# A change to a kernel

A Trainium2 kernel in raw Bass. Each change is traced through the code before it is run; then its result is given, and at the end why.

## The inputs

From the reference program:

~~~python
kernel_name = 'mk_flamingo_gated_d1_seqx_r8_3654a6'
~~~

The reference program's inputs, by name, type and shape:

~~~text
x: float32 [8, 128, 256]
ctx_2048: float32 [8, 128, 256]
g_xattn: float32 [1]
g_ffn: float32 [1]
L0_xattn_w: float32 [256]
L0_xattn_u: float32 [256]
L0_ffn_SU_ug: float32 [256]
L0_ffn_SU_dp: float32 [1024]
L0_ffn_Wscale_ug: float32 [2048]
L0_ffn_Wscale_dp: float32 [256]
L0_ffn_W_up: float32 [1024, 256]
L0_ffn_W_gate: float32 [1024, 256]
L0_ffn_W_down: float32 [256, 1024]
~~~

## The kernel

This version passes the check below.

~~~python
from contextlib import ExitStack
import concourse.bass as bass
from concourse import mybir
F32 = mybir.dt.float32
F32R = mybir.dt.float32r
ALU = mybir.AluOpType
ACT = mybir.ActivationFunctionType
P = 128
NB = 8
C = 256
INTER = 1024
CT = C // P
JT = INTER // P
GB = 2
NG = NB // GB
GT = GB * P
PAD = P + 1
SLOTS = NG * JT
EPS = 1e-5
C_MAX, C_MIN = 56.0, -50.0
M_NEG, M_POS = 0.45, 0.05
SCALE_UG = C ** -0.5
SCALE_DP = INTER ** -0.5
V_W, V_U, V_SUG, V_SDP, V_SUP, V_SGATE, V_SOUT = 0, 2, 4, 6, 14, 22, 30
NV = 32
NBANKS = 4
LAG = 5
RING = 4
PE_STAGES = {
    -1: [("keys", 0), ("values", 0), ("w", 0), ("w", 1), ("w_rest", 1), ("w", 2), ("w", 3), ("w_rest", 3), ("y", 0), ("keys", 1), ("w", 4), ("w", 5),
         ("w_rest", 5), ("turn", 0), ("fwht", 0), ("w", 6), ("w", 7), ("w_rest", 7)],
    0: [("values", 1)],
    2: [("d", 0), ("d", 1)], 3: [("keys", 2), ("values", 2), ("d", 2), ("d", 3)], 4: [("y", 1), ("m", 0), ("m", 1)], 5: [("m", 2), ("m", 3)],
    6: [("turn", 1)], 7: [("fwht", 1)],
    10: [("keys", 3), ("values", 3)], 11: [("y", 2)], 14: [("turn", 2)], 15: [("fwht", 2)],
    18: [("y", 3)], 20: [("turn", 3)], 22: [("fwht", 3)]}
ACT_STAGES = {
    -1: [("setup", 0), ("keys", 0), ("log_table", 0), ("w_hi", 0), ("recip", 0), ("w_hi", 1), ("w_lo", 1), ("w_hi", 2), ("w_hi", 3), ("w_lo", 3),
         ("keys", 1), ("silu_table", 0), ("w_hi", 4), ("w_hi", 5), ("w_lo", 5), ("turn", 0), ("fwht", 0), ("w_hi", 6), ("w_hi", 7), ("w_lo", 7)],
    1: [("scale", 1)],
    2: [("d_hi", 0), ("d_hi", 1)], 3: [("exp_block", (1, 2)), ("d_hi", 2), ("d_hi", 3)], 4: [("m_hi", 0), ("m_hi", 1)], 5: [("m_hi", 2), ("m_hi", 3)],
    6: [("turn", 1)], 7: [("fwht", 1)],
    10: [("exp_block", (2, 3))], 14: [("turn", 2)], 15: [("fwht", 2)],
    17: [("exp_block", (3, None))], 20: [("turn", 3)], 22: [("fwht", 3)]}
DVE_STAGES = {
    -1: [("stats1", 0), ("norm1", 0), ("setup", 0), ("scan_a", 0), ("mix_den", 0), ("av", 0), ("scan_av", 0), ("mix_num", 0), ("quotient", 0),
         ("w_lo", 0), ("residual", 0), ("norm2", 0), ("stats1", 1), ("norm1", 1), ("w_lo", 2), ("turn", 0), ("w_lo", 4), ("fwht", 0), ("w_lo", 6)],
    0: [("av", 1)], 1: [("fly", 0), ("fly", 1)], 2: [("fly", 2), ("scan_a", 1), ("mix_den", 1), ("d_lo", 0), ("d_lo", 1)],
    3: [("scan_av", 1), ("mix_num", 1), ("stats1", 2), ("norm1", 2), ("d_lo", 2), ("d_lo", 3)], 4: [("quotient", 1), ("m_lo", 0), ("m_lo", 1)],
    5: [("residual", 1), ("m_lo", 2), ("m_lo", 3), ("norm2", 1)], 6: [("turn", 1)], 7: [("av", 2), ("fwht", 1)],
    8: [("scan_a", 2), ("mix_den", 2)], 9: [("stats1", 3), ("norm1", 3)], 10: [("scan_av", 2), ("mix_num", 2)], 11: [("quotient", 2)],
    12: [("residual", 2)], 13: [("norm2", 2)], 14: [("av", 3), ("turn", 2)], 15: [("fwht", 2), ("scan_a", 3), ("mix_den", 3)],
    16: [("scan_av", 3), ("mix_num", 3)], 18: [("quotient", 3)], 19: [("residual", 3), ("norm2", 3)], 20: [("turn", 3)], 22: [("fwht", 3)]}
POOL_STAGES = {
    -1: [("rstd1", 0), ("setup", 0), ("error", 0), ("rstd2", 0), ("scale", 0), ("fly", 0), ("rstd1", 1), ("fly", 1), ("fly", 2)],
    2: [("rstd1", 2)], 3: [("error", 1)], 4: [("rstd2", 1)], 9: [("rstd1", 3)], 10: [("error", 2)], 11: [("rstd2", 2)],
    17: [("error", 3)], 18: [("rstd2", 3)]}
def stages(table):
    return [item for q in range(-1, SLOTS) for item in table.get(q, [])]
ORDER = []
for q in range(-1, SLOTS):
    if q >= 0:
        ORDER.append(("up", q))
    ORDER += [item for item in PE_STAGES.get(q, []) if item[0] in ("w", "d", "m")]
INDEX = {item: n for n, item in enumerate(ORDER)}
KZ_FILLS = [item for item in stages(PE_STAGES) if item[0] in ("keys", "turn")]
VX_FILLS = [item for item in stages(PE_STAGES) if item[0] in ("values", "fwht")]
HI_ON_ACT = [(name[0], n) for name, n in stages(ACT_STAGES) if name.endswith("_hi")]
LO_ON_ACT = [(name[0], n) for name, n in stages(ACT_STAGES) if name.endswith("_lo")]
LO_ON_DVE = [(name[0], n) for name, n in stages(DVE_STAGES) if name.endswith("_lo")]
def build(nc, x, ctx, vecs, gates, consts, steps, w_up, w_gate, w_down, out):
    with ExitStack() as stack:
        def sb(name, shape, dt=F32):
            return stack.enter_context(nc.sbuf_tensor(name, shape, dt))
        def bank(name):
            return stack.enter_context(nc.psum_tensor(name, [P, 512], F32))
        def sem(name):
            return stack.enter_context(nc.semaphore(name))
        X = sb("X", [P, NB, C])
        V = sb("V", [P, NB, C])
        VR = sb("VR", [NV, P])
        VT = sb("VT", [P, NV])
        GATE = sb("GATE", [P, 2])
        TG = sb("TG", [P, 2])
        HI = sb("HI", [P, 2 * P])
        HP = sb("HP", [P, P], F32R)
        HN = sb("HN", [P, P], F32R)
        NI = sb("NI", [P, P], F32R)
        STEP = sb("STEP", [P, CT, GT])
        STEPR = sb("STEPR", [P, CT, GT], F32R)
        NEGW = sb("NEGW", [CT, P])
        WPLUS = sb("WPLUS", [P, P], F32R)
        DEC = sb("DEC", [P, CT])
        NHALF = sb("NHALF", [P, GB])
        SUMU = sb("SUMU", [P, CT])
        CUR = sb("CUR", [P, CT])
        RATIO = sb("RATIO", [P, CT])
        MPOS = sb("MPOS", [P, CT])
        NEGM = sb("NEGM", [P, CT])
        D = sb("D", [P, CT, GB, PAD])
        ALPHA = sb("ALPHA", [P, JT])
        OUTS = sb("OUTS", [P, CT])
        WN = sb("WN", [P, 2, JT, C])
        WTH = sb("WTH", [P, 2, JT, CT, P], F32R)
        WTL = sb("WTL", [P, 2, JT, CT, P], F32R)
        DN = sb("DN", [P, CT, JT, P])
        DB = sb("DB", [P, CT, JT, P])
        DTH = sb("DTH", [P, JT, C], F32R)
        DTL = sb("DTL", [P, JT, C], F32R)
        MH = sb("MH", [P, JT, C], F32R)
        ML = sb("ML", [P, JT, C], F32R)
        BS1, BS2 = (sb(n, [P, GB, 6]) for n in ("BS1", "BS2"))
        MV1, MV2 = (sb(n, [P, GB, 2]) for n in ("MV1", "MV2"))
        VE1, VE2, RS1, RS2 = (sb(n, [P, GB]) for n in ("VE1", "VE2", "RS1", "RS2"))
        XHAT = sb("XHAT", [P, GB, C])
        Z = sb("Z", [P, GB, C])
        EA = sb("EA", [P, NG, CT, GB, PAD])
        EV = sb("EV", [P, NG, CT, GB, PAD])
        SQ = sb("SQ", [P, CT, GB, PAD])
        SP_ = sb("SP_", [P, CT, GB, PAD])
        NUM, DEN, LND, R0, ERR, Y0, Y = (sb(n, [P, CT, GB, P]) for n in ("NUM", "DEN", "LND", "R0", "ERR", "Y0", "Y"))
        ZH = sb("ZH", [P, CT, GT], F32R)
        ZL = sb("ZL", [P, CT, GT], F32R)
        FH = sb("FH", [P, 2, CT, GT], F32R)
        FL = sb("FL", [P, 2, CT, GT], F32R)
        S = sb("S", [P, RING, GT])
        H = sb("H", [P, RING, GT])
        HH = sb("HH", [P, JT, GT], F32R)
        HL = sb("HL", [P, JT, GT], F32R)
        UG = [bank(f"UG{i}") for i in range(NBANKS)]
        OD = bank("OD")
        KZ = bank("KZ")
        VX = bank("VX")
        YB = bank("YB")
        IDENT = HI[:, P:2 * P]
        x_in = [sem(f"x{i}_in") for i in range(3)]
        ctx_in = [sem(f"ctx{i}_in") for i in range(3)]
        const_in, vec_in, step_in, gate_in, stored = (sem(n) for n in ("const_in", "vec_in", "step_in", "gate_in", "stored"))
        w_in = {(m, h): sem(f"w{m}{h}_in") for m in range(2) for h in range(2)}
        wd_in = [sem(f"wd{t}_in") for t in range(CT)]
        step_clear, plus_clear, pads, d_clear, half = (sem(n) for n in ("step_clear", "plus_clear", "pads", "d_clear", "half"))
        vecs_turned, vecs_kept, tanh_gate, decay_ready, c_ready, m_ready, ratio_ready, decay_set = (sem(n) for n in (
            "vecs_turned", "vecs_kept", "tanh_gate", "decay_ready", "c_ready", "m_ready", "ratio_ready", "decay_set"))
        consts_r, wplus, steps_r, alpha, outs = (sem(n) for n in ("consts_r", "wplus", "steps_r", "alpha", "outs"))
        bank_full, rest_full = sem("bank_full"), sem("rest_full")
        bank_hi, lo_on_act, bank_read = sem("bank_hi"), sem("lo_on_act"), sem("bank_read")
        wd_scaled = [sem(f"wd{t}_scaled") for t in range(CT)]
        fly_pool, fly_dve = sem("fly_pool"), sem("fly_dve")
        stats1, mv1, ve1, rstd1, xhat, k_turned, v_turned, a_ready, av_ready = (sem(n) for n in (
            "stats1", "mv1", "ve1", "rstd1", "xhat", "k_turned", "v_turned", "a_ready", "av_ready"))
        scanned, mixed, ln_ready, r0_ready, err_ready, y0_ready, y_ready, y_turned = (sem(n) for n in (
            "scanned", "mixed", "ln_ready", "r0_ready", "err_ready", "y0_ready", "y_ready", "y_turned"))
        x1_ready, stats2, mv2, ve2, rstd2, z_ready, z_turned, z_hi, z_lo, f_full, f_hi, f_lo = (sem(n) for n in (
            "x1_ready", "stats2", "mv2", "ve2", "rstd2", "z_ready", "z_turned", "z_hi", "z_lo", "f_full", "f_hi", "f_lo"))
        silu_ready, h_ready, h_hi, h_lo, down_full, out_ready = (sem(n) for n in (
            "silu_ready", "h_ready", "h_hi", "h_lo", "down_full", "out_ready"))
        x_v = x.rearrange("b p c -> p b c")
        ctx_v = ctx.rearrange("b p c -> p b c")
        out_v = out.rearrange("b p c -> p b c")
        def fill(item):
            return UG[INDEX[item] % NBANKS]
        def wait_lo(eng, item):
            if item in LO_ON_ACT:
                eng.wait_ge(lo_on_act, LO_ON_ACT.index(item) + 1)
            else:
                eng.wait_ge(bank_read, LO_ON_DVE.index(item) + 1)
        def wait_bank_free(eng, item):
            n = INDEX[item] - NBANKS
            if n >= 0:
                last = ORDER[n]
                if last[0] == "up":
                    eng.wait_ge(h_ready, last[1] + 1)
                else:
                    wait_lo(eng, last)
        def n_hi(item):
            return HI_ON_ACT.index(item) + 1
        def parts(item):
            kind, n = item
            if kind == "w":
                m, j = n % 2, 2 * (n // 2)
                return [t[:, m, j:j + 2, :, :].rearrange("p j t q -> p (j t q)") for t in (WTH, WTL)]
            return [t[:, 2 * n:2 * n + 2, :].rearrange("p j c -> p (j c)") for t in ((DTH, DTL) if kind == "d" else (MH, ML))]
        def fly(eng, t, done, step):
            src, dst = (DN, DB) if step % 2 == 0 else (DB, DN)
            s, d = (a[:, t, :, :].rearrange("p (n two h) q -> p n two (h q)", two=2, h=1 << step) for a in (src, dst))
            if step == 0:
                eng.wait_ge(wd_scaled[t], 1)
            else:
                eng.wait_ge(done, 2 * step)
            eng.tensor_tensor(d[:, :, 0, :], s[:, :, 0, :], s[:, :, 1, :], ALU.add).then_inc(done, 1)
            eng.tensor_tensor(d[:, :, 1, :], s[:, :, 0, :], s[:, :, 1, :], ALU.subtract).then_inc(done, 1)
        def arrival(g):
            return min(g, 2)
        block = stack.enter_context(nc.Block())
        @block.sync
        def _(sp):
            def load_x(i):
                b = slice(GB * i, GB * (i + 1) if i < 2 else NB)
                sp.dma_start(X[:, b, :], x_v[:, b, :]).then_inc(x_in[i], 16)
            def load_ctx(i):
                b = slice(GB * i, GB * (i + 1) if i < 2 else NB)
                sp.dma_start(V[:, b, :], ctx_v[:, b, :]).then_inc(ctx_in[i], 16)
            load_x(0)
            sp.dma_start(VR[:, :], vecs).then_inc(vec_in, 16)
            sp.dma_start(HI[:, :], consts).then_inc(const_in, 16)
            sp.wait_ge(step_clear, 1)
            for r in (0, 32):
                sp.dma_start(STEP[r:r + CT, :, :].rearrange("p t n -> p (t n)"), steps).then_inc(step_in, 16)
            load_ctx(0)
            sp.dma_start(GATE[:, :], gates).then_inc(gate_in, 16)
            for h in range(2):
                if h:
                    load_x(1)
                    load_ctx(1)
                for m, w in enumerate((w_gate, w_up)):
                    j = slice(h * JT // 2, (h + 1) * JT // 2)
                    sp.dma_start(WN[:, m, j, :], w.rearrange("(t p) c -> p t c", p=P)[:, j, :]).then_inc(w_in[m, h], 16)
            for t in range(CT):
                sp.dma_start(DN[:, t, :, :], w_down.rearrange("(t p) (j q) -> p t j q", p=P, q=P)[:, t, :, :]).then_inc(wd_in[t], 16)
            load_x(2)
            load_ctx(2)
            for g in range(NG):
                sp.wait_ge(out_ready, g + 1)
                sp.dma_start(out_v[:, GB * g:GB * (g + 1), :], X[:, GB * g:GB * (g + 1), :]).then_inc(stored, 16)
            sp.wait_ge(stored, 16 * NG)
        @block.gpsimd
        def _(pool):
            pool.memset(STEP[:, :, :], 0.0).then_inc(step_clear, 1)
            pool.memset(WPLUS[:, :].bitcast(F32), 0.0).then_inc(plus_clear, 1)
            pool.memset(NHALF[:, :], -0.5).then_inc(half, 1)
            pool.memset(D[:, :, :, :], 0.0).then_inc(d_clear, 1)
            pool.memset(EA[:, :, :, :, 0:1], 0.0).then_inc(pads, 1)
            pool.memset(EV[:, :, :, :, 0:1], 0.0).then_inc(pads, 1)
            def stage(name, g):
                if name == "setup":
                    pool.wait_ge(d_clear, 1)
                    pool.wait_ge(decay_ready, 2)
                    for t in range(CT):
                        pool.tensor_scalar(D[:, t, :, 1:PAD], D[:, t, :, 1:PAD], 1.0, DEC[:, t:t + 1], ALU.mult, ALU.add).then_inc(decay_set, 1)
                    pool.wait_ge(tanh_gate, 2)
                    pool.tensor_scalar(OUTS[:, :], VT[:, V_SOUT:V_SOUT + CT], TG[:, 1:2], 1.0, ALU.mult, ALU.mult).then_inc(outs, 1)
                    pool.tensor_scalar(ALPHA[:, :], VT[:, V_SUP:V_SUP + JT], SCALE_DP, 1.0, ALU.mult, ALU.mult).then_inc(alpha, 1)
                    pool.wait_ge(alpha, 1)
                    pool.tensor_tensor(ALPHA[:, :], ALPHA[:, :], VT[:, V_SDP:V_SDP + JT], ALU.mult).then_inc(alpha, 1)
                elif name in ("rstd1", "rstd2"):
                    ve, VE, rstd, RS = (ve1, VE1, rstd1, RS1) if name == "rstd1" else (ve2, VE2, rstd2, RS2)
                    pool.wait_ge(half, 1)
                    pool.wait_ge(ve, g + 1)
                    pool.tensor_tensor(RS[:, :], VE[:, :], NHALF[:, :], ALU.pow).then_inc(rstd, 1)
                elif name == "error":
                    pool.wait_ge(r0_ready, g + 1)
                    pool.tensor_tensor(ERR[:, :, :, :], DEN[:, :, :, :], R0[:, :, :, :], ALU.mult).then_inc(err_ready, 1)
                elif name == "scale":
                    pool.wait_ge(outs, 1)
                    pool.wait_ge(wd_in[g], 16)
                    pool.tensor_scalar(DN[:, g, :, :], DN[:, g, :, :], OUTS[:, g:g + 1], 1.0, ALU.mult, ALU.mult).then_inc(wd_scaled[g], 1)
                elif name == "fly":
                    fly(pool, 0, fly_pool, g)
            for q in range(-1, SLOTS):
                if q >= 0:
                    pool.wait_ge(h_hi, q + 1)
                    pool.tensor_tensor(HL[:, q % JT, :], H[:, q % RING, :], HH[:, q % JT, :].bitcast(F32), ALU.subtract).then_inc(h_lo, 1)
                for name, g in POOL_STAGES.get(q, []):
                    stage(name, g)
        @block.scalar
        def _(act):
            def keys(g):
                act.wait_ge(k_turned, g + 1)
                if g == 0:
                    act.wait_ge(m_ready, 2)
                    act.wait_ge(pads, 1)
                for t in range(CT):
                    i = act.activation(EA[:, g, t, :, 1:PAD], KZ[:, t * GT:(t + 1) * GT].rearrange("p (b q) -> p b q", b=GB),
                                       ACT.Exp, bias=NEGM[:, t:t + 1])
                i.then_inc(a_ready, 1)
            def reciprocal(g):
                act.wait_ge(mixed, 2 * g + 1)
                act.activation(LND[:, :, :, :], DEN[:, :, :, :], ACT.Ln).then_inc(ln_ready, 1)
                act.wait_ge(ln_ready, g + 1)
                act.activation(R0[:, :, :, :], LND[:, :, :, :], ACT.Exp, scale=-1.0).then_inc(r0_ready, 1)
            def stage(name, g):
                if name == "setup":
                    act.preload_act_table_set("exp_and_others")
                    act.wait_ge(const_in, 16)
                    act.activation(HP[:, :], HI[:, 0:P], ACT.Copy).then_inc(consts_r, 1)
                    act.activation(HN[:, :], HI[:, 0:P], ACT.Copy, scale=-1.0).then_inc(consts_r, 1)
                    act.activation(NI[:, :], IDENT, ACT.Copy, scale=-1.0).then_inc(consts_r, 1)
                    act.wait_ge(decay_ready, 1)
                    act.activation(DEC[:, :], DEC[:, :], ACT.Exp).then_inc(decay_ready, 1)
                    act.wait_ge(gate_in, 16)
                    act.activation(TG[:, 0:1], GATE[:, 0:1], ACT.Tanh, scale=-1.0).then_inc(tanh_gate, 1)
                    act.activation(TG[:, 1:2], GATE[:, 1:2], ACT.Tanh).then_inc(tanh_gate, 1)
                    act.wait_ge(c_ready, 3)
                    act.activation(RATIO[:, :], CUR[:, :], ACT.Exp).then_inc(ratio_ready, 1)
                elif name == "keys":
                    keys(g)
                elif name == "recip":
                    reciprocal(g)
                elif name == "log_table":
                    act.preload_act_table_set("natural_log_exp_and_others")
                elif name == "silu_table":
                    act.preload_act_table_set("silu_and_others")
                elif name == "exp_block":
                    act.preload_act_table_set("natural_log_exp_and_others")
                    reciprocal(g[0])
                    if g[1] is not None:
                        keys(g[1])
                    act.preload_act_table_set("silu_and_others")
                elif name == "scale":
                    act.wait_ge(outs, 1)
                    act.wait_ge(wd_in[g], 16)
                    act.activation(DN[:, g, :, :], DN[:, g, :, :], ACT.Copy, scale=OUTS[:, g:g + 1]).then_inc(wd_scaled[g], 1)
                elif name.endswith("_hi"):
                    item = (name[0], g)
                    act.wait_ge(bank_full, INDEX[item] + 1)
                    act.activation(parts(item)[0], fill(item)[:, :], ACT.Copy).then_inc(bank_hi, 1)
                elif name.endswith("_lo"):
                    item = (name[0], g)
                    act.wait_ge(rest_full, LO_ON_ACT.index(item) + 1)
                    act.activation(parts(item)[1], fill(item)[:, :], ACT.Copy).then_inc(lo_on_act, 1)
                elif name == "turn":
                    act.wait_ge(z_turned, g + 1)
                    for t in range(CT):
                        act.activation(ZH[:, t, :], KZ[:, t * GT:(t + 1) * GT], ACT.Copy, scale=VT[:, V_SUG + t:V_SUG + t + 1]).then_inc(z_hi, 1)
                elif name == "fwht":
                    act.wait_ge(f_full, g + 1)
                    act.activation(FH[:, g % 2, :, :], VX[:, :].rearrange("p (t n) -> p t n", t=CT), ACT.Copy, scale=SCALE_UG).then_inc(f_hi, 1)
            def hi(q):
                act.wait_ge(h_ready, q + 1)
                act.activation(HH[:, q % JT, :], H[:, q % RING, :], ACT.Copy).then_inc(h_hi, 1)
            def gate(q):
                j = q % JT
                act.wait_ge(bank_full, INDEX["up", q] + 1)
                act.activation(S[:, q % RING, :], fill(("up", q))[:, 0:GT], ACT.Silu, scale=VT[:, V_SGATE + j:V_SGATE + j + 1]).then_inc(silu_ready, 1)
                if q:
                    hi(q - 1)
            for q in range(-1, SLOTS):
                if q >= 0:
                    gate(q)
                for name, g in ACT_STAGES.get(q, []):
                    stage(name, g)
            hi(SLOTS - 1)
        @block.vector
        def _(dve):
            def statistics(g, BS, stats, MV, mv, VE, ve):
                for b in range(GB):
                    dve.bn_stats(BS[:, b, :], X[:, GB * g + b, :]).then_inc(stats, 1)
                dve.wait_ge(stats, (g + 1) * GB)
                for b in range(GB):
                    i = dve.bn_aggr(MV[:, b, :], BS[:, b, :])
                i.then_inc(mv, 1)
                dve.wait_ge(mv, g + 1)
                dve.tensor_scalar(VE[:, :], MV[:, :, 1], EPS, None, ALU.add).then_inc(ve, 1)
            def normalise(g, dst, MV, RS, rstd, ready):
                dve.wait_ge(rstd, g + 1)
                for b in range(GB):
                    i = dve.tensor_scalar(dst[:, b, :], X[:, GB * g + b, :], MV[:, b, 0:1], RS[:, b:b + 1], ALU.subtract, ALU.mult)
                i.then_inc(ready, 1)
            def stage(name, g):
                if name == "stats1":
                    dve.wait_ge(x_in[arrival(g)], 16)
                    if g:
                        dve.wait_ge(xhat, g)
                    statistics(g, BS1, stats1, MV1, mv1, VE1, ve1)
                elif name == "norm1":
                    if g:
                        dve.wait_ge(k_turned, g)
                    normalise(g, XHAT, MV1, RS1, rstd1, xhat)
                elif name == "av":
                    if g == 0:
                        dve.wait_ge(pads, 2)
                    dve.wait_ge(v_turned, g + 1)
                    dve.wait_ge(a_ready, g + 1)
                    dve.tensor_tensor(EV[:, g, :, :, 1:PAD].rearrange("p t b q -> p (t b) q"), EA[:, g, :, :, 1:PAD].rearrange("p t b q -> p (t b) q"),
                                      VX[:, :].rearrange("p (n q) -> p n q", q=P), ALU.mult).then_inc(av_ready, 1)
                elif name in ("scan_a", "scan_av"):
                    n, ready, src, dst = (0, a_ready, EA, SQ) if name == "scan_a" else (1, av_ready, EV, SP_)
                    if g == 0:
                        dve.wait_ge(decay_set, 2)
                    else:
                        dve.wait_ge(mixed, 2 * g - 1 + n)
                    dve.wait_ge(ready, g + 1)
                    flat = "p t b q -> p (t b q)"
                    dve.tensor_tensor_scan(dst[:, :, :, :].rearrange(flat), D[:, :, :, :].rearrange(flat), src[:, g, :, :, :].rearrange(flat),
                                           0.0, ALU.mult, ALU.add).then_inc(scanned, 1)
                elif name in ("mix_den", "mix_num"):
                    n, dst, cur, state = (0, DEN, EA, SQ) if name == "mix_den" else (1, NUM, EV, SP_)
                    if g == 0:
                        dve.wait_ge(ratio_ready, 1)
                    else:
                        dve.wait_ge(y_ready, g)
                    dve.wait_ge(scanned, 2 * g + n + 1)
                    for t in range(CT):
                        i = dve.scalar_tensor_tensor(out=dst[:, t, :, :], in0=cur[:, g, t, :, 1:PAD], scalar=RATIO[:, t:t + 1],
                                                     in1=state[:, t, :, 0:P], op0=ALU.mult, op1=ALU.add)
                    i.then_inc(mixed, 1)
                elif name == "quotient":
                    dve.wait_ge(r0_ready, g + 1)
                    dve.wait_ge(mixed, 2 * g + 2)
                    dve.tensor_tensor(Y0[:, :, :, :], NUM[:, :, :, :], R0[:, :, :, :], ALU.mult).then_inc(y0_ready, 1)
                    dve.wait_ge(err_ready, g + 1)
                    dve.wait_ge(y0_ready, g + 1)
                    dve.scalar_tensor_tensor(out=Y[:, :, :, :].rearrange("p t b q -> p (t b q)"), in0=ERR[:, :, :, :].rearrange("p t b q -> p (t b q)"),
                                             scalar=2.0, in1=Y0[:, :, :, :].rearrange("p t b q -> p (t b q)"), op0=ALU.subtract,
                                             op1=ALU.mult).then_inc(y_ready, 1)
                elif name == "residual":
                    dve.wait_ge(y_turned, g + 1)
                    xg = X[:, GB * g:GB * (g + 1), :]
                    dve.scalar_tensor_tensor(out=xg, in0=YB[:, :].rearrange("p (b c) -> p b c", b=GB), scalar=TG[:, 0:1], in1=xg,
                                             op0=ALU.mult, op1=ALU.add).then_inc(x1_ready, 1)
                    dve.wait_ge(x1_ready, g + 1)
                    statistics(g, BS2, stats2, MV2, mv2, VE2, ve2)
                elif name == "norm2":
                    normalise(g, Z, MV2, RS2, rstd2, z_ready)
                elif name == "turn":
                    dve.wait_ge(z_hi, CT * (g + 1))
                    for t in range(CT):
                        i = dve.scalar_tensor_tensor(out=ZL[:, t, :], in0=KZ[:, t * GT:(t + 1) * GT], scalar=VT[:, V_SUG + t:V_SUG + t + 1],
                                                     in1=ZH[:, t, :].bitcast(F32), op0=ALU.mult, op1=ALU.subtract)
                    i.then_inc(z_lo, 1)
                elif name == "fwht":
                    dve.wait_ge(f_hi, g + 1)
                    dve.scalar_tensor_tensor(out=FL[:, g % 2, :, :].rearrange("p t n -> p (t n)"), in0=VX[:, :], scalar=SCALE_UG,
                                             in1=FH[:, g % 2, :, :].rearrange("p t n -> p (t n)").bitcast(F32),
                                             op0=ALU.mult, op1=ALU.subtract).then_inc(f_lo, 1)
                elif name == "fly":
                    fly(dve, 1, fly_dve, g)
                elif name.endswith("_lo"):
                    item = (name[0], g)
                    dve.wait_ge(bank_hi, n_hi(item))
                    hi, lo = parts(item)
                    dve.tensor_tensor(lo, fill(item)[:, :], hi.bitcast(F32), ALU.subtract).then_inc(bank_read, 1)
            def setup():
                dve.wait_ge(vecs_turned, 1)
                dve.tensor_copy(VT[:, :], YB[:, 0:NV]).then_inc(vecs_kept, 1)
                dve.wait_ge(vec_in, 16)
                dve.tensor_scalar(NEGW[:, :], VR[V_W:V_W + CT, :], 0.0, -1.0, ALU.max, ALU.mult).then_inc(wplus, 1)
                dve.wait_ge(vecs_kept, 1)
                dve.tensor_scalar(DEC[:, :], VT[:, V_W:V_W + CT], 0.0, None, ALU.min).then_inc(decay_ready, 1)
                dve.wait_ge(wplus, 1)
                dve.wait_ge(plus_clear, 1)
                dve.tensor_copy(WPLUS[0:CT, :], NEGW[:, :]).then_inc(wplus, 1)
                dve.tensor_scalar(SUMU[:, :], VT[:, V_W:V_W + CT], 0.0, None, ALU.max).then_inc(c_ready, 1)
                dve.wait_ge(wplus, 2)
                dve.tensor_tensor(WPLUS[32:32 + CT, :], NEGW[:, :], WPLUS[0:CT, :].bitcast(F32), ALU.subtract).then_inc(wplus, 1)
                dve.wait_ge(step_in, 32)
                dve.tensor_copy(STEPR[:, :, :], STEP[:, :, :]).then_inc(steps_r, 1)
                dve.wait_ge(c_ready, 1)
                dve.tensor_tensor(SUMU[:, :], SUMU[:, :], VT[:, V_U:V_U + CT], ALU.add).then_inc(c_ready, 1)
                dve.wait_ge(c_ready, 2)
                dve.tensor_scalar(CUR[:, :], SUMU[:, :], C_MAX, C_MIN, ALU.min, ALU.max).then_inc(c_ready, 1)
                dve.wait_ge(c_ready, 3)
                dve.tensor_scalar(MPOS[:, :], CUR[:, :], 0.0, -M_POS, ALU.max, ALU.mult).then_inc(m_ready, 1)
                dve.wait_ge(m_ready, 1)
                dve.scalar_tensor_tensor(out=NEGM[:, :], in0=CUR[:, :], scalar=-M_NEG, in1=MPOS[:, :], op0=ALU.mult, op1=ALU.add).then_inc(m_ready, 1)
            def out(g):
                dve.wait_ge(down_full, g + 1)
                xg = X[:, GB * g:GB * (g + 1), :]
                dve.tensor_tensor(xg, OD[:, :].rearrange("p (b c) -> p b c", b=GB), xg, ALU.add).then_inc(out_ready, 1)
            def hidden(q):
                j = q % JT
                dve.wait_ge(silu_ready, q + 1)
                if q == 0:
                    dve.wait_ge(alpha, 2)
                if q >= RING:
                    dve.wait_ge(h_lo, q - RING + 1)
                dve.scalar_tensor_tensor(out=H[:, q % RING, :], in0=S[:, q % RING, :], scalar=ALPHA[:, j:j + 1], in1=fill(("up", q))[:, GT:2 * GT],
                                         op0=ALU.mult, op1=ALU.mult).then_inc(h_ready, 1)
            for q in range(-1, SLOTS):
                if q >= JT + LAG and (q - LAG) % JT == 0:
                    out((q - LAG) // JT - 1)
                if q >= 0:
                    hidden(q)
                for name, g in DVE_STAGES.get(q, []):
                    if name == "setup":
                        setup()
                    else:
                        stage(name, g)
            out(NG - 1)
        @block.tensor
        def _(pe):
            def wait_read(item, fills):
                n = fills.index(item)
                if n:
                    name, g = fills[n - 1]
                    pe.wait_ge({"keys": a_ready, "turn": z_lo, "values": av_ready, "fwht": f_lo}[name], g + 1)
            def stage(name, g):
                if name == "keys":
                    wait_read(("keys", g), KZ_FILLS)
                    pe.wait_ge(xhat, g + 1)
                    for t in range(CT):
                        for b in range(GB):
                            pe.matmul(KZ[:, t * GT + b * P:t * GT + (b + 1) * P], XHAT[:, b, t * P:(t + 1) * P], IDENT, is_transpose=True,
                                      start=(t == 0 and b == 0), stop=False, skip_group_check=True)
                    if g == 0:
                        pe.wait_ge(wplus, 3)
                        pe.wait_ge(steps_r, 1)
                    for t in range(CT):
                        i = pe.matmul(KZ[:, t * GT:(t + 1) * GT], WPLUS[:, :], STEPR[:, t, :], start=False, stop=True, skip_group_check=True)
                    i.then_inc(k_turned, 1)
                elif name == "values":
                    pe.wait_ge(ctx_in[arrival(g)], 16)
                    wait_read(("values", g), VX_FILLS)
                    for t in range(CT):
                        for b in range(GB):
                            i = pe.transpose(VX[:, t * GT + b * P:t * GT + (b + 1) * P], V[:, GB * g + b, t * P:(t + 1) * P], IDENT)
                    i.then_inc(v_turned, 1)
                elif name == "y":
                    pe.wait_ge(y_ready, g + 1)
                    for b in range(GB):
                        for t in range(CT):
                            i = pe.transpose(YB[:, b * C + t * P:b * C + (t + 1) * P], Y[:, t, b, :], IDENT)
                    i.then_inc(y_turned, 1)
                elif name == "turn":
                    wait_read(("turn", g), KZ_FILLS)
                    pe.wait_ge(z_ready, g + 1)
                    for t in range(CT):
                        for b in range(GB):
                            i = pe.transpose(KZ[:, t * GT + b * P:t * GT + (b + 1) * P], Z[:, b, t * P:(t + 1) * P], IDENT)
                    i.then_inc(z_turned, 1)
                elif name == "fwht":
                    wait_read(("fwht", g), VX_FILLS)
                    for o in range(CT):
                        for n, part in enumerate((ZH, ZL)):
                            if n == 1 and o == 0:
                                pe.wait_ge(z_lo, g + 1)
                            for t in range(CT):
                                if n == 0 and o == 0:
                                    pe.wait_ge(z_hi, CT * g + t + 1)
                                i = pe.matmul(VX[:, o * GT:(o + 1) * GT], (HN if o and t else HP)[:, :], part[:, t, :],
                                              start=(n == 0 and t == 0), stop=(n == 1 and t == CT - 1))
                    i.then_inc(f_full, 1)
            def prep(item):
                kind, n = item
                wait_bank_free(pe, item)
                if kind == "m":
                    if n == 0:
                        pe.wait_ge(consts_r, 3)
                    wait_lo(pe, ("d", n))
                    for h, part in enumerate((DTH, DTL)):
                        i = pe.matmul(fill(item)[:, :], HP[:, :], part[:, 2 * n:2 * n + 2, :].rearrange("p j c -> p (j c)"), start=(h == 0), stop=(h == 1))
                    i.then_inc(bank_full, 1)
                    return
                m, j0 = n % 2, 2 * (n // 2)
                if kind == "w":
                    pe.wait_ge(w_in[m, j0 // (JT // 2)], 16)
                elif n == 0:
                    pe.wait_ge(fly_pool, 6)
                    pe.wait_ge(fly_dve, 6)
                for i in range(2):
                    for t in range(CT):
                        o = (i * CT + t) * P
                        src = WN[:, m, j0 + i, t * P:(t + 1) * P] if kind == "w" else DB[:, t, 2 * n + i, :]
                        a = pe.transpose(fill(item)[:, o:o + P], src, IDENT) if item not in LO_ON_ACT else pe.matmul(
                            fill(item)[:, o:o + P], src, IDENT, is_transpose=True, start=(o == 0), stop=False, skip_group_check=True)
                a.then_inc(bank_full, 1)
            def take_hi_off(item):
                pe.wait_ge(bank_hi, n_hi(item))
                pe.wait_ge(consts_r, 3)
                pe.matmul(fill(item)[:, :], NI[:, :], parts(item)[0], start=False, stop=True, skip_group_check=True).then_inc(rest_full, 1)
            def up(q):
                g, j = divmod(q, JT)
                if j == 0:
                    pe.wait_ge(f_lo, g + 1)
                if q < JT and j % 2 == 0:
                    wait_lo(pe, ("w", j))
                    wait_lo(pe, ("w", j + 1))
                wait_bank_free(pe, ("up", q))
                for m in range(2):
                    n = 0
                    for t in range(CT):
                        for w, f in ((WTH, FH), (WTH, FL), (WTL, FH)):
                            a = pe.matmul(fill(("up", q))[:, m * GT:(m + 1) * GT], w[:, m, j, t, :], f[:, g % 2, t, :], start=(n == 0), stop=(n == 5))
                            n += 1
                a.then_inc(bank_full, 1)
            def down(q):
                g, j = divmod(q, JT)
                pe.wait_ge(h_lo, q + 1)
                if j == 0 and g:
                    pe.wait_ge(out_ready, g)
                if q < JT and j % 2 == 0:
                    wait_lo(pe, ("m", j // 2))
                for b in range(GB):
                    for n, (h, m) in enumerate(((HH, MH), (HH, ML), (HL, MH))):
                        a = pe.matmul(OD[:, b * C:(b + 1) * C], h[:, j, b * P:(b + 1) * P], m[:, j, :],
                                      start=(j == 0 and b == 0 and n == 0), stop=(j == JT - 1 and n == 2), skip_group_check=True)
                if j == JT - 1:
                    a.then_inc(down_full, 1)
            pe.wait_ge(const_in, 16)
            pe.wait_ge(vec_in, 16)
            pe.transpose(YB[:, 0:NV], VR[:, :], HI[0:NV, P:P + NV]).then_inc(vecs_turned, 1)
            for q in range(-1, SLOTS):
                if q >= 0:
                    up(q)
                for name, g in PE_STAGES.get(q, []):
                    if name == "w_rest":
                        take_hi_off(("w", g))
                    elif name in ("w", "d", "m"):
                        prep((name, g))
                    else:
                        stage(name, g)
                if q >= LAG:
                    down(q - LAG)
            for q in range(SLOTS - LAG, SLOTS):
                down(q)
def hadamard(n):
    import numpy as np
    h = np.ones((1, 1), np.float32)
    while h.shape[0] < n:
        h = np.block([[h, h], [h, -h]])
    return h
def kernel(**inputs):
    import concourse.bacc as bacc
    import numpy as np
    from concourse.bass_utils import run_bass_kernel_spmd
    flat = ("L0_xattn_w", "L0_xattn_u", "L0_ffn_SU_ug", "L0_ffn_SU_dp", "L0_ffn_Wscale_ug", "L0_ffn_Wscale_dp")
    arrays = {
        "x": np.ascontiguousarray(inputs["x"]),
        "ctx": np.ascontiguousarray(inputs["ctx_2048"]),
        "vecs": np.concatenate([np.asarray(inputs[n]) for n in flat]).reshape(NV, P),
        "gates": np.ascontiguousarray(np.broadcast_to(np.concatenate([np.asarray(inputs["g_xattn"]), np.asarray(inputs["g_ffn"])]), (P, 2))),
        "consts": np.ascontiguousarray(np.concatenate([hadamard(P), np.eye(P, dtype=np.float32)], axis=1)),
        "steps": np.kron(np.eye(CT, dtype=np.float32), np.tile(np.arange(P, dtype=np.float32), GB)),
        "w_up": np.ascontiguousarray(inputs["L0_ffn_W_up"]),
        "w_gate": np.ascontiguousarray(inputs["L0_ffn_W_gate"]),
        "w_down": np.ascontiguousarray(inputs["L0_ffn_W_down"]),
    }
    nc = bacc.Bacc("TRN2", target_bir_lowering=False, num_devices=1)
    arrays = {f"in_{n}": a for n, a in arrays.items()}
    args = [nc.dram_tensor(n, a.shape, F32, kind="ExternalInput").ap() for n, a in arrays.items()]
    out = nc.dram_tensor("out_0", (NB, P, C), F32, kind="ExternalOutput").ap()
    build(nc, *args, out)
    return run_bass_kernel_spmd(nc, [arrays], core_ids=[0]).results[0]["out_0"]
~~~

## The check

Each version is built for the chip and then run in the instruction-level simulator with its race detector on. The run must end, and the outputs must be finite and agree with the reference within bounds. A version can fail by a data race, a semaphore race, a deadlock, NaN or inf, wrong values, a read of memory that it has not written, or a refusal by the build. The simulator fills memory that was never written with NaN and refuses most reads of bytes that still belong to an earlier tile. The race detector takes semaphore waits and drains, with what follows from them, as order. Queue order serves between TensorE's matmuls and transposes, except in the row-tile case below; on another engine it does not order a compute instruction's write after an earlier compute instruction's read, whatever the distance. It also counts as data races, when nothing orders them, two engines on one PSUM bank and 32-partition quadrant, reads included; two matmuls from different row tiles of one tiling mode into one bank and quadrant; and two Pool instructions in which different Q7 cores both read or both write the same 16 partitions, the cores being counted from each operand's start partition. A wait on an engine's compute instruction covers its earlier compute instructions. Most reads of SBUF or PSUM bytes last written under another tensor's name are refused, padding included.

## Change 1, to the kernel above

~~~diff
--- before.py
+++ after.py
@@ -43,14 +43,14 @@
     10: [("exp_block", (2, 3))], 14: [("turn", 2)], 15: [("fwht", 2)],
     17: [("exp_block", (3, None))], 20: [("turn", 3)], 22: [("fwht", 3)]}
 DVE_STAGES = {
-    -1: [("stats1", 0), ("norm1", 0), ("setup", 0), ("scan_a", 0), ("mix_den", 0), ("av", 0), ("scan_av", 0), ("mix_num", 0), ("quotient", 0),
-         ("w_lo", 0), ("residual", 0), ("norm2", 0), ("stats1", 1), ("norm1", 1), ("w_lo", 2), ("turn", 0), ("w_lo", 4), ("fwht", 0), ("w_lo", 6)],
+    -1: [("stats1", 0), ("norm1", 0), ("setup", 0), ("scan_a", 0), ("mix_den", 0), ("av", 0), ("scan_av", 0), ("mix_num", 0), ("estimate", 0), ("newton", 0),
+         ("w_lo", 0), ("residual", 0), ("stats2", 0), ("norm2", 0), ("stats1", 1), ("norm1", 1), ("w_lo", 2), ("turn", 0), ("w_lo", 4), ("fwht", 0), ("w_lo", 6)],
     0: [("av", 1)], 1: [("fly", 0), ("fly", 1)], 2: [("fly", 2), ("scan_a", 1), ("mix_den", 1), ("d_lo", 0), ("d_lo", 1)],
-    3: [("scan_av", 1), ("mix_num", 1), ("stats1", 2), ("norm1", 2), ("d_lo", 2), ("d_lo", 3)], 4: [("quotient", 1), ("m_lo", 0), ("m_lo", 1)],
-    5: [("residual", 1), ("m_lo", 2), ("m_lo", 3), ("norm2", 1)], 6: [("turn", 1)], 7: [("av", 2), ("fwht", 1)],
-    8: [("scan_a", 2), ("mix_den", 2)], 9: [("stats1", 3), ("norm1", 3)], 10: [("scan_av", 2), ("mix_num", 2)], 11: [("quotient", 2)],
-    12: [("residual", 2)], 13: [("norm2", 2)], 14: [("av", 3), ("turn", 2)], 15: [("fwht", 2), ("scan_a", 3), ("mix_den", 3)],
-    16: [("scan_av", 3), ("mix_num", 3)], 18: [("quotient", 3)], 19: [("residual", 3), ("norm2", 3)], 20: [("turn", 3)], 22: [("fwht", 3)]}
+    3: [("scan_av", 1), ("mix_num", 1), ("stats1", 2), ("norm1", 2), ("d_lo", 2), ("d_lo", 3)], 4: [("estimate", 1), ("newton", 1), ("m_lo", 0), ("m_lo", 1)],
+    5: [("residual", 1), ("stats2", 1), ("m_lo", 2), ("m_lo", 3), ("norm2", 1)], 6: [("turn", 1)], 7: [("av", 2), ("fwht", 1)],
+    8: [("scan_a", 2), ("mix_den", 2)], 9: [("stats1", 3), ("norm1", 3)], 10: [("scan_av", 2), ("mix_num", 2)], 11: [("estimate", 2), ("newton", 2)],
+    12: [("residual", 2), ("stats2", 2)], 13: [("norm2", 2)], 14: [("av", 3), ("turn", 2)], 15: [("fwht", 2), ("scan_a", 3), ("mix_den", 3)],
+    16: [("scan_av", 3), ("mix_num", 3)], 18: [("estimate", 3), ("newton", 3)], 19: [("residual", 3), ("stats2", 3), ("norm2", 3)], 20: [("turn", 3)], 22: [("fwht", 3)]}
 POOL_STAGES = {
     -1: [("rstd1", 0), ("setup", 0), ("error", 0), ("rstd2", 0), ("scale", 0), ("fly", 0), ("rstd1", 1), ("fly", 1), ("fly", 2)],
     2: [("rstd1", 2)], 3: [("error", 1)], 4: [("rstd2", 1)], 9: [("rstd1", 3)], 10: [("error", 2)], 11: [("rstd2", 2)],
@@ -67,6 +67,7 @@
 VX_FILLS = [item for item in stages(PE_STAGES) if item[0] in ("values", "fwht")]
 HI_ON_ACT = [(name[0], n) for name, n in stages(ACT_STAGES) if name.endswith("_hi")]
 LO_ON_ACT = [(name[0], n) for name, n in stages(ACT_STAGES) if name.endswith("_lo")]
+RESTS = [(name[0], n) for name, n in stages(PE_STAGES) if name.endswith("_rest")]
 LO_ON_DVE = [(name[0], n) for name, n in stages(DVE_STAGES) if name.endswith("_lo")]
 def build(nc, x, ctx, vecs, gates, consts, steps, w_up, w_gate, w_down, out):
     with ExitStack() as stack:
@@ -157,6 +158,9 @@
         x_v = x.rearrange("b p c -> p b c")
         ctx_v = ctx.rearrange("b p c -> p b c")
         out_v = out.rearrange("b p c -> p b c")
+        def total(g, b):
+            last = g == NG - 1 and b == GB - 1
+            return (VX if last else OD)[:, (0 if last else b * C):(C if last else (b + 1) * C)]
         def fill(item):
             return UG[INDEX[item] % NBANKS]
         def wait_lo(eng, item):
@@ -219,10 +223,11 @@
                 sp.dma_start(DN[:, t, :, :], w_down.rearrange("(t p) (j q) -> p t j q", p=P, q=P)[:, t, :, :]).then_inc(wd_in[t], 16)
             load_x(2)
             load_ctx(2)
-            for g in range(NG):
-                sp.wait_ge(out_ready, g + 1)
-                sp.dma_start(out_v[:, GB * g:GB * (g + 1), :], X[:, GB * g:GB * (g + 1), :]).then_inc(stored, 16)
-            sp.wait_ge(stored, 16 * NG)
+            leaving = [slice(GB * g, GB * (g + 1)) for g in range(NG - 1)] + [slice(b, b + 1) for b in range(NB - GB, NB)]
+            for n, b in enumerate(leaving):
+                sp.wait_ge(out_ready, n + 1)
+                sp.dma_start(out_v[:, b, :], X[:, b, :]).then_inc(stored, 16)
+            sp.wait_ge(stored, 16 * len(leaving))
         @block.gpsimd
         def _(pool):
             pool.memset(STEP[:, :, :], 0.0).then_inc(step_clear, 1)
@@ -231,6 +236,14 @@
             pool.memset(D[:, :, :, :], 0.0).then_inc(d_clear, 1)
             pool.memset(EA[:, :, :, :, 0:1], 0.0).then_inc(pads, 1)
             pool.memset(EV[:, :, :, :, 0:1], 0.0).then_inc(pads, 1)
+            pool.wait_ge(vec_in, 16)
+            pool.tensor_scalar(NEGW[:, :], VR[V_W:V_W + CT, :], 0.0, -1.0, ALU.max, ALU.mult).then_inc(wplus, 1)
+            pool.wait_ge(wplus, 1)
+            pool.wait_ge(plus_clear, 1)
+            pool.tensor_copy(WPLUS[0:CT, :], NEGW[:, :]).then_inc(wplus, 1)
+            pool.wait_ge(wplus, 2)
+            pool.tensor_tensor(WPLUS[32:32 + CT, :], NEGW[:, :], WPLUS[0:CT, :].bitcast(F32), ALU.subtract).then_inc(wplus, 1)
+            pool.wait_ge(wplus, 3)
             def stage(name, g):
                 if name == "setup":
                     pool.wait_ge(d_clear, 1)
@@ -285,6 +298,8 @@
                     act.activation(HP[:, :], HI[:, 0:P], ACT.Copy).then_inc(consts_r, 1)
                     act.activation(HN[:, :], HI[:, 0:P], ACT.Copy, scale=-1.0).then_inc(consts_r, 1)
                     act.activation(NI[:, :], IDENT, ACT.Copy, scale=-1.0).then_inc(consts_r, 1)
+                    act.wait_ge(step_in, 32)
+                    act.activation(STEPR[:, :, :], STEP[:, :, :], ACT.Copy).then_inc(steps_r, 1)
                     act.wait_ge(decay_ready, 1)
                     act.activation(DEC[:, :], DEC[:, :], ACT.Exp).then_inc(decay_ready, 1)
                     act.wait_ge(gate_in, 16)
@@ -316,7 +331,7 @@
                     act.activation(parts(item)[0], fill(item)[:, :], ACT.Copy).then_inc(bank_hi, 1)
                 elif name.endswith("_lo"):
                     item = (name[0], g)
-                    act.wait_ge(rest_full, LO_ON_ACT.index(item) + 1)
+                    act.wait_ge(rest_full, RESTS.index(item) + 1)
                     act.activation(parts(item)[1], fill(item)[:, :], ACT.Copy).then_inc(lo_on_act, 1)
                 elif name == "turn":
                     act.wait_ge(z_turned, g + 1)
@@ -394,10 +409,11 @@
                         i = dve.scalar_tensor_tensor(out=dst[:, t, :, :], in0=cur[:, g, t, :, 1:PAD], scalar=RATIO[:, t:t + 1],
                                                      in1=state[:, t, :, 0:P], op0=ALU.mult, op1=ALU.add)
                     i.then_inc(mixed, 1)
-                elif name == "quotient":
+                elif name == "estimate":
                     dve.wait_ge(r0_ready, g + 1)
                     dve.wait_ge(mixed, 2 * g + 2)
                     dve.tensor_tensor(Y0[:, :, :, :], NUM[:, :, :, :], R0[:, :, :, :], ALU.mult).then_inc(y0_ready, 1)
+                elif name == "newton":
                     dve.wait_ge(err_ready, g + 1)
                     dve.wait_ge(y0_ready, g + 1)
                     dve.scalar_tensor_tensor(out=Y[:, :, :, :].rearrange("p t b q -> p (t b q)"), in0=ERR[:, :, :, :].rearrange("p t b q -> p (t b q)"),
@@ -408,6 +424,9 @@
                     xg = X[:, GB * g:GB * (g + 1), :]
                     dve.scalar_tensor_tensor(out=xg, in0=YB[:, :].rearrange("p (b c) -> p b c", b=GB), scalar=TG[:, 0:1], in1=xg,
                                              op0=ALU.mult, op1=ALU.add).then_inc(x1_ready, 1)
+                elif name == "stats2":
+                    if g:
+                        dve.wait_ge(z_ready, g)
                     dve.wait_ge(x1_ready, g + 1)
                     statistics(g, BS2, stats2, MV2, mv2, VE2, ve2)
                 elif name == "norm2":
@@ -433,18 +452,9 @@
             def setup():
                 dve.wait_ge(vecs_turned, 1)
                 dve.tensor_copy(VT[:, :], YB[:, 0:NV]).then_inc(vecs_kept, 1)
-                dve.wait_ge(vec_in, 16)
-                dve.tensor_scalar(NEGW[:, :], VR[V_W:V_W + CT, :], 0.0, -1.0, ALU.max, ALU.mult).then_inc(wplus, 1)
                 dve.wait_ge(vecs_kept, 1)
                 dve.tensor_scalar(DEC[:, :], VT[:, V_W:V_W + CT], 0.0, None, ALU.min).then_inc(decay_ready, 1)
-                dve.wait_ge(wplus, 1)
-                dve.wait_ge(plus_clear, 1)
-                dve.tensor_copy(WPLUS[0:CT, :], NEGW[:, :]).then_inc(wplus, 1)
                 dve.tensor_scalar(SUMU[:, :], VT[:, V_W:V_W + CT], 0.0, None, ALU.max).then_inc(c_ready, 1)
-                dve.wait_ge(wplus, 2)
-                dve.tensor_tensor(WPLUS[32:32 + CT, :], NEGW[:, :], WPLUS[0:CT, :].bitcast(F32), ALU.subtract).then_inc(wplus, 1)
-                dve.wait_ge(step_in, 32)
-                dve.tensor_copy(STEPR[:, :, :], STEP[:, :, :]).then_inc(steps_r, 1)
                 dve.wait_ge(c_ready, 1)
                 dve.tensor_tensor(SUMU[:, :], SUMU[:, :], VT[:, V_U:V_U + CT], ALU.add).then_inc(c_ready, 1)
                 dve.wait_ge(c_ready, 2)
@@ -476,7 +486,10 @@
                         setup()
                     else:
                         stage(name, g)
-            out(NG - 1)
+            for b in range(GB):
+                dve.wait_ge(down_full, NG + b)
+                xb = X[:, GB * (NG - 1) + b, :]
+                dve.tensor_tensor(xb, total(NG - 1, b), xb, ALU.add).then_inc(out_ready, 1)
         @block.tensor
         def _(pe):
             def wait_read(item, fills):
@@ -520,6 +533,7 @@
                     i.then_inc(z_turned, 1)
                 elif name == "fwht":
                     wait_read(("fwht", g), VX_FILLS)
+                    pe.wait_ge(consts_r, 2)
                     for o in range(CT):
                         for n, part in enumerate((ZH, ZL)):
                             if n == 1 and o == 0:
@@ -534,8 +548,7 @@
                 kind, n = item
                 wait_bank_free(pe, item)
                 if kind == "m":
-                    if n == 0:
-                        pe.wait_ge(consts_r, 3)
+                    pe.wait_ge(consts_r, 1)
                     wait_lo(pe, ("d", n))
                     for h, part in enumerate((DTH, DTL)):
                         i = pe.matmul(fill(item)[:, :], HP[:, :], part[:, 2 * n:2 * n + 2, :].rearrange("p j c -> p (j c)"), start=(h == 0), stop=(h == 1))
@@ -544,7 +557,7 @@
                 m, j0 = n % 2, 2 * (n // 2)
                 if kind == "w":
                     pe.wait_ge(w_in[m, j0 // (JT // 2)], 16)
-                elif n == 0:
+                else:
                     pe.wait_ge(fly_pool, 6)
                     pe.wait_ge(fly_dve, 6)
                 for i in range(2):
@@ -582,10 +595,10 @@
                     wait_lo(pe, ("m", j // 2))
                 for b in range(GB):
                     for n, (h, m) in enumerate(((HH, MH), (HH, ML), (HL, MH))):
-                        a = pe.matmul(OD[:, b * C:(b + 1) * C], h[:, j, b * P:(b + 1) * P], m[:, j, :],
-                                      start=(j == 0 and b == 0 and n == 0), stop=(j == JT - 1 and n == 2), skip_group_check=True)
-                if j == JT - 1:
-                    a.then_inc(down_full, 1)
+                        a = pe.matmul(total(g, b), h[:, j, b * P:(b + 1) * P], m[:, j, :],
+                                      start=(j == 0 and n == 0 and (b == 0 or g == NG - 1)), stop=(j == JT - 1 and n == 2), skip_group_check=True)
+                    if j == JT - 1 and (b == GB - 1 or g == NG - 1):
+                        a.then_inc(down_full, 1)
             pe.wait_ge(const_in, 16)
             pe.wait_ge(vec_in, 16)
             pe.transpose(YB[:, 0:NV], VR[:, :], HI[0:NV, P:P + NV]).then_inc(vecs_turned, 1)
~~~

### Trace

1. Hunks in order.
- DVE_STAGES: `quotient` becomes `estimate` plus `newton`, and `residual` is split into `residual` plus `stats2`. Touches Y0, Y, X, BS2, MV2, VE2.
- `RESTS`: new list from PE_STAGES.
- `total(g, b)`: destination of the down product, OD or VX.
- SP: five output DMAs on `out_ready` and `stored`, where there were four.
- Pool: now builds NEGW and WPLUS, with `vec_in`, `plus_clear`, `wplus`.
- ACT setup: now writes STEPR, with `step_in` and `steps_r`; `_lo` waits by `RESTS`.
- DVE: `stats2` waits on `z_ready`; setup loses seven work and wait groups; the final `out` is split by batch.
- PE: `fwht` waits `consts_r` 2, `m` waits `consts_r` 1, every `d` waits for the flies, `down` uses `total`, and `down_full` increments change.

2. Stage tables. At g=0..3, `estimate` and `newton` stand next to each other, so the instruction order is that of `quotient`. `newton` waits `err_ready` g+1 and `y0_ready` g+1. Y0 for g overwrites what `newton(g-1)` read; `mix_den(g)` has `dve.wait_ge(y_ready, g)`, and it stands before `estimate(g)`. All four groups appear in both lists, and no "quotient" name is left in the table.

3. `stats2` waits `z_ready` g for g ≥ 1. Can that hang? `norm2(0)` is in stage -1 and `stats2(1)` in stage 5; `norm2(1)` is in 5 and `stats2(2)` in 12; `norm2(2)` is in 13 and `stats2(3)` in 19. The increment always comes earlier on DVE. Every `residual` is followed by its `stats2`, which waits `x1_ready` g+1 before `bn_stats` reads X. The Pool read of VE2 for g-1 is behind `rstd2` g, which `norm2(g-1)` waited for. BS2, MV2 and VE2 are safe to rewrite.

4. `RESTS` gives (w,1), (w,3), (w,5), (w,7), and LO_ON_ACT gives the same four in the same order. The wait values 1..4 are unchanged.

5. WPLUS on Pool. `NEGW` waits `vec_in` 16, the full count of one DMA. `wplus` goes 1 (NEGW), 2 (rows 0:2), 3 (rows 32:34), with a wait before each dependent instruction. The copy also waits `plus_clear`, so the memset is ordered first. PE waits `wplus` 3 before reading all 128 rows; the remaining rows hold the memset zeros. All operands are in SBUF, so the ban on Pool touching PSUM is not met. An F32R output of a Pool subtract already occurs in HL; for the Pool copy to F32R and for Pool's `max` the Trainium skill does not say anything against them, and the arithmetic is elementwise fp32.

6. Does the Q7 core rule catch the write at partition 32? Counted from its start partition, `WPLUS[32:34]` is written by core 0, while full-width memsets write partitions 32..47 by core 2. The Trainium skill, in "GPSIMD Engine Reference", says consecutive Pool instructions are no barrier between cores and asks for a completion-semaphore wait. Before it stands `pool.wait_ge(wplus, 2)`, which covers all five SBUF-wide memsets and the pad memsets issued earlier. After it stands `pool.wait_ge(wplus, 3)`, so D in setup and RS1 in `rstd1` start later. Both sides are closed by those lines. The inputs NEGW and WPLUS both start at partition 0.

7. STEPR on ACT. `act.wait_ge(step_in, 32)` covers both DMAs in full, and SP issued them after `step_clear` 1, so the zeroed rows are ordered too. ACT writes [128, 2, 256] F32R by Copy, the form used for HP. PE waits `steps_r` 1. Could ACT stall for ever? `step_in` needs only SP and the first Pool memset, neither of which needs ACT.

8. DVE setup's removed waits: `vec_in`, `wplus` 1 and 2, `plus_clear`, `step_in`. DVE reads no VR, NEGW, WPLUS or STEP any more. What is left: VT behind `vecs_turned`, DEC and SUMU behind `vecs_kept` 1, the in-place SUMU behind `c_ready` 1, CUR behind 2, MPOS behind 3, NEGM behind `m_ready` 1. ACT's in-place DEC waits `decay_ready` 1. The EV pads have `pads` 2 in `av(0)`, and D has `decay_set` 2. Nothing leaned on the removed waits.

9. `consts_r`: ACT increments HP, HN, NI in that order, and ACT is strict FIFO with completion increments on each. `m` reads HP and waits 1; `fwht` reads HP and HN and waits 2; `take_hi_off` reads NI and waits 3. DN/DB for `d`: waits 6 and 6 reach six increments per fly (three steps of two), already met for n > 0.

10. `total`. For g=0..2: OD halves, start only at j=0, b=0, n=0, so b=1 overwrites where bits are clear. For g=3: b=0 goes to OD[:, 0:256] and b=1 to VX[:, 0:256], each with its own start at j=0, n=0, in separate banks. As "PSUM — Partial Sum Buffer" of the Trainium skill has it, the start clears bits over the whole bank; neither bank holds another open group then.

11. Is VX still being read when `down(24)` writes it? The last VX fill is `fwht(3)` in stage 22. `up(24)` waits `f_lo` 4; DVE's FL(3) read of VX comes behind `f_hi` 4, so ACT's read is done as well. `down(24)` is issued in trip q=29, after `up(24)` on PE. No later stage fills VX. OD: `down(24)` waits `out_ready` 3, given by DVE's `out(2)`.

12. `down_full`: g=0,1,2 increment at b=1, giving 1, 2, 3. At q=31, j=7: b=0 gives 4 and b=1 gives 5. DVE waits 1, 2, 3 in `out`, at q=13, 21, 29, then `NG + b` = 4 and 5. At 4 DVE reads OD while PE writes VX: different banks, and PE has no OD write left. Queue order on PE makes 4 cover the b=0 group.

13. Final stores. `leaving` is [0:2], [2:4], [4:6], [6:7], [7:8]: five entries, waits 1..5. `out_ready` gets 3 from `out` and 2 from the tail. `stored` ends at 80 = 16·5, one wait for the full total. The last operands are [128, 256] each, with one PSUM input. The write of X after `norm2(3)` read it is ordered through `z_ready`, PE and `down_full`.

14. No fault was found. The riskiest new accesses are the VX accumulation, closed by `pe.wait_ge(f_lo, g + 1)` in `up(24)`, and the Pool write at partition 32, closed by the waits on `wplus` 2 and 3. What stays open is only how the build takes the Pool copy to F32R. The version is forecast to pass.

Verdict before the run: it passes the check (chance of passing: 91 in 100).

### Result

The version passed the check.

## Why change 1 passed

A near version failed with a data race:

~~~text
RaceCondition: Serialization hazard (Pool instruction with Q7 core 0 writing SBUF partitions 32-47 then Pool instruction with Q7 core 2 writing SBUF partitions 32-47): the earlier instruction is Pool instruction #14 and engine Pool is only synchronized with Pool instructions through #13 when the current instruction issues; two Q7 cores both reading, or both writing, the same 16 SBUF partitions at the same time can corrupt data and hang the Pool engine (seen on trn2 hardware). Make the Pool engine wait for the earlier instruction's completion before it issues the current one.
Earlier instruction:
[cut]
~~~

From that version to this one:

~~~diff
--- before.py
+++ after.py
@@ -244,4 +244,5 @@
             pool.wait_ge(wplus, 2)
             pool.tensor_tensor(WPLUS[32:32 + CT, :], NEGW[:, :], WPLUS[0:CT, :].bitcast(F32), ALU.subtract).then_inc(wplus, 1)
+            pool.wait_ge(wplus, 3)
             def stage(name, g):
                 if name == "setup":
@@ -533,4 +534,5 @@
                 elif name == "fwht":
                     wait_read(("fwht", g), VX_FILLS)
+                    pe.wait_ge(consts_r, 2)
                     for o in range(CT):
                         for n, part in enumerate((ZH, ZL)):
@@ -547,6 +549,5 @@
                 wait_bank_free(pe, item)
                 if kind == "m":
-                    if n == 0:
-                        pe.wait_ge(consts_r, 3)
+                    pe.wait_ge(consts_r, 1)
                     wait_lo(pe, ("d", n))
                     for h, part in enumerate((DTH, DTL)):
@@ -557,5 +558,5 @@
                 if kind == "w":
                     pe.wait_ge(w_in[m, j0 // (JT // 2)], 16)
-                elif n == 0:
+                else:
                     pe.wait_ge(fly_pool, 6)
                     pe.wait_ge(fly_dve, 6)
~~~

The easiest place to break was the move of the WPLUS build to Pool. `pool.tensor_tensor(WPLUS[32:32 + CT, :], ...)` starts at partition 32, so Q7 core 0 writes partitions 32-47 there. A Pool write that starts at partition 0 and spans all 128 partitions uses core 2 for those partitions.

The near version differs in this area by one missing line, `pool.wait_ge(wplus, 3)`. Its message names core 0 then core 2, both writing SBUF partitions 32-47, with the earlier instruction not yet waited for. The pair is likely the WPLUS subtract and the RS1 write in `rstd1` for g=0. The waits there, `half` 1 and `ve` 1, do not cover the subtract. The added line makes Pool wait for its third increment first. On the other side, `pool.wait_ge(wplus, 2)` covers the earlier full-width memsets.

The rule comes from the check and the message. The GPSIMD page of the Trainium skill adds that consecutive Pool instructions are no barrier between cores. In the kernel before the change DVE did this work, so no such Pool pair existed.

The other three edits add or lower PE waits. The near version's message is not about them. Its `consts_r` values were already reached through `take_hi_off`, which waits 3 earlier on PE.

The trace in hindsight. The forecast was right. Step 6 decided it: it found the write at partition 32 and closed both sides with the `wplus` 2 and 3 waits, naming RS1 as a following write.

Step 1 is false in "loses seven work and wait groups": setup loses nine lines, four instructions and five waits. Step 6 is false in "all five SBUF-wide memsets": there are four besides the two pad memsets, STEP, WPLUS, NHALF and D, and all six span the 128 partitions. Neither slip affects the conclusion.

The pass settles the doubt of steps 5 and 14 about the Pool copy to F32R, for the build and the simulator. A chip run is not run.

To carry over. When work that starts at a partition other than 0 moves to Pool, count the Q7 cores from each operand's start partition and check for a completion wait both before it and before the next Pool instruction that touches the same 16 partitions with another core.
